# A change to a kernel

A Trainium2 kernel in raw Bass for eight cores. Each change is traced through the code before it is run; then its result is given, and at the end why.

## The inputs

The reference program's inputs, by name, type and shape, before any split over the cores:

~~~text
L0_attn_x: float32 [2, 4096, 2048]
L0_attn_w_dq: float32 [2048, 128]
L0_attn_gamma_q: float32 [128]
L0_attn_w_uq: float32 [128, 2048]
L0_attn_w_dkv: float32 [2048, 192]
L0_attn_gamma_kv: float32 [128]
L0_attn_w_ukv: float32 [128, 1280]
L0_attn_w_o: float32 [4096, 2048]
L0_ffn_w_up: float32 [4096, 2048]
L0_ffn_w_down: float32 [2048, 4096]
~~~

## The kernel

This version passes the check below. Parts that the changes do not touch are left out, as marked.

~~~python
import contextlib
import numpy as np
import ml_dtypes
import concourse.bass as bass
import concourse.mybir as mybir
from concourse.bass_utils import run_bass_kernel_spmd
F32 = mybir.dt.float32
BF16 = mybir.dt.bfloat16
FP16 = mybir.dt.float16
I32 = mybir.dt.int32
I16 = mybir.dt.int16
AF = mybir.ActivationFunctionType
# ... lines 13 to 15 left out
B, S, D = 2, 4096, 2048
H, NKV = 16, 4
# ... lines 18 to 23 left out
P = 128
NCH = 8
OWN = 8
# ... lines 27 to 29 left out
class Counts:
    def __init__(self, at=None):
        self.known = at
        self.at = {}
        self.n = {}
    def up(self, sem, *name, by=1):
        self.n[sem] = self.n.get(sem, 0) + by
# ... lines 37 to 42 left out
    def now(self, sem):
        return self.n.get(sem, 0)
# ... lines 45 to 50 left out
def attention_pairs():
    pairs = []
    for i in range(OWN):
        for g in range(NKV):
# ... lines 55 to 57 left out
            for kt in range(0, 4 * i, 2):
                runs.append(([(kt, 0, 0, 512), (kt + 1, 0, 512, 512)], False))
            for r, (tiles, diag) in enumerate(runs):
                pairs.append(Pair(n, tiles, diag, r == 0, r == len(runs) - 1))
    return pairs
PAIRS = attention_pairs()
# ... lines 64 to 68 left out
    while _at in SUM_AT or PAIRS[_at].diag:
        _at += 1
    SUM_AT[_at] = _k
STREAM = [("x", k) for k in range(32)]
for k in range(16):
    STREAM += [("wo", 2 * k), ("ws", 3 * k), ("wo", 2 * k + 1), ("ws", 3 * k + 1), ("ws", 3 * k + 2)]
# ... lines 75 to 82 stand in the diff
for _p, _it in enumerate(STREAM):
    _s = _p % 5 if _p < N5 else (0, 1, 2, 5)[(_p - N5) % 4]
    SLOT[_it], PRIOR[_it] = _s, _user[_s]
    _uses[_s] += 1
    _user[_s] = _it
    LAND[_it] = 16 * _uses[_s]
RING_END = {s: [it for it in STREAM[:N5] if SLOT[it] == s][-1] for s in (3, 4)}
# ... lines 90 to 94 left out
def _write(c):
    nc = bass.Bass("TRN2", target_bir_lowering=False,
                   detect_race_conditions=False)
    def din(name, shape, dtype=F32):
        return nc.dram_tensor(name, list(shape), dtype,
                              kind="ExternalInput").ap()
    x_pc = din("x_pc", (32, P, D))
    x_own = din("x_own", (OWN * P, D))
# ... lines 103 to 111 left out
    out_own = nc.dram_tensor("out_own", [OWN * P, D], F32,
# ... lines 113 to 118 left out
    with top:
# ... lines 120 to 124 left out
        def at(name, cols, dtype, off, rows=P):
            return nc.alloc_sbuf_tensor_at(name, [rows, cols], dtype, offset=off)
# ... lines 127 to 131 left out
        R_I = region(16384)
        R_S = region(4096)
        Q4 = [at(f"q4_{i}", D, BF16, R_Q + 4096 * i) for i in range(OWN)]
        ring = [at(f"ring{i}", D, F32, R_R + 8192 * i) for i in range(3)]
        ring += [at(f"ring{i + 3}", D, F32, R_Y + 8192 * i) for i in range(2)]
        ring += [at("ring5", D, F32, R_I)]
# ... lines 138 to 165 left out
        ksq = at("ksq", D, BF16, R_I)
        qsq = at("qsq", D, BF16, R_I + 4096)
        wuqf = at("wuqf", D, F32, R_I + 8192)
        wuvf = at("wuvf", 8 * CKV, F32, R_W)
        Wp = [at(f"wp{h}", D, BF16, R_W + 4096 * h) for h in range(H)]
        wob = [at(f"wob{i}", D, BF16, R_I + 4096 * ((i + 2) % 4)) for i in range(4)]
# ... lines 172 to 177 left out
        def dg_of(n):
            return dgE if n < 4 else dg[n % 2]
        hT = at("hT", 32 * 1024, BF16, R_W)
        hTi = at("hTi", 32 * 1024, I16, R_W)
        hmx = at("hmx", 1024, F32, R_I + 8192)
        idenf = at("idenf", P, F32, R_I + 12288)
# ... lines 184 to 190 stand in the diff
        wq = [at(f"wq{i}", D, BF16, R_K + 4096 * i) for i in range(8)]
        rl = [at(f"rl{i}", 512, F32, R_S + 2048 * i) for i in range(2)]
        def small(name, cols, dtype=F32):
            nbytes = cols * (2 if dtype == BF16 else 4)
            return at(name, cols, dtype, region((nbytes + 31) // 32 * 32))
        constb = small("constb", NCB, BF16)
        iden, selb = constb[:, 0:P], constb[:, 160:292]
        onesb = small("onesb", P, BF16)
        onesf = small("onesf", P)
        wsum = small("wsum", NPC)
        wt = small("wt", 4)
        km = small("km", 8)
        qm = small("qm", 8)
        kmx = small("kmx", 1)
        rt = small("rt", 8)
        bounds_at = region(256)
        ex, negB = at("ex", 32, F32, bounds_at), at("negB", 32, F32, bounds_at + 128)
        iden16 = at("iden16", P, FP16, bounds_at)
        rec = small("rec", 12)
        supv, rsupv, sdnv, rsdnv = small("supv", 1), small("rsupv", 1), small("sdnv", 1), small("rsdnv", 1)
        sq1, sq127, srow2 = small("sq1", OWN), small("sq127", OWN), small("srow2", OWN)
# ... lines 212 to 217 stand in the diff
        assert end[0] <= nc.sbuf_usable_end, end[0] - nc.sbuf_usable_end
        ps = top.enter_context(nc.psum_tensor("ps", [P, 4096], F32))
        psb = ps.bitcast(BF16)
        psh = ps.bitcast(FP16)
        def bank(b):
            return ps[:, b * 512:(b + 1) * 512]
# ... lines 224 to 232 left out
        xres_landed = [sem(f"xres_landed{t}") for t in range(OWN)]
        spilled = [sem(f"x1_spilled{t}") for t in range(4)]
        res_landed = [sem(f"res_landed{t}") for t in range(4)]
        out_stored = sem("out_stored")
        pe1, dve1, act1, pool1 = sem("pe_kv"), sem("dve_kv"), sem("act_kv"), sem("pool_kv")
        pe2, dve2, act2, pool2 = sem("pe_att"), sem("dve_att"), sem("act_att"), sem("pool_att")
        pe3, dve3, act3 = sem("pe_out"), sem("dve_out"), sem("act_out")
        pe4_, dve4_, act4_, pool4_ = sem("ffn_pe"), sem("ffn_dve"), sem("ffn_act"), sem("ffn_pool")
        NCONST = 2 * 16
        FEW, EARLY = 5, 8
        BOUNDS = ((0, FEW), (FEW, OWN))
# ... lines 244 to 249 left out
            return 6 if n < 4 else 7
        SUMS_AT, SPREAD_AT = {}, {}
        for n_ in range(32):
            k_ = LAST_OF[n_] + 2 if n_ >= 4 else EARLY + 3 * n_
            SUMS_AT.setdefault(k_, []).append(n_)
# ... lines 255 to 262 stand in the diff
                        yield q, half
        UP_BANK = ((4, 5, 0, 1), (2, 3, 6, 7))
        TURN_BANK, SCALE_BANK = (5, 3), (4, 6)
        DOWN_BANK = ((5, 0, 1, 2, 3, 7, 4, 5),) + ((0, 1, 2, 6, 3, 7, 4, 5),) * 3
        def consumed(e, item):
# ... lines 268 to 270 left out
            elif kind == "wo":
                e.wait_ge(pool2, c("pool2", "wo", k))
            elif kind == "ws" and k < 48:
                e.wait_ge(dve2, c("dve2", "ws", k))
            elif kind == "ws":
# ... lines 276 to 280 left out
        with nc.Block() as blk:
            @blk.sync
            def _(s):
                sources = {"x": x_pc, "wo": wo_pc, "ws": w_pc, "wf": w_pc}
# ... lines 285 to 289 left out
                def residual(t):
                    s.dma_start(out=y1[t][:], in_=x_own[t * P:(t + 1) * P, :]).then_inc(xres_landed[t], 16)
                s.dma_start(out=wdkvf[:], in_=wdkv_t).then_inc(wdkv_landed, 16)
                s.dma_start(out=wdqf[:], in_=wdq_t).then_inc(wdq_landed, 16)
                for item in STREAM[:N5]:
# ... lines 295 to 298 left out
                    elif item == ("x", 4):
# ... lines 300 to 302 left out
                residual(0)
                residual(1)
                for item in STREAM[N5:N5 + 2]:
                    piece(item)
                s.wait_ge(pe2, c("pe2", "pv", len(PAIRS) - 1))
                s.wait_ge(pe2, c("pe2", "wunit", 63))
                residual(2)
                residual(3)
                for item in STREAM[N5 + 2:N5 + 6]:
# ... lines 312 to 323 stand in the diff
                    landed(p, ("x", n))
                    if n >= 4:
                        p.wait_ge(pe1, c("pe1", "x", n - 4))
                    src = ring[SLOT[("x", n)]]
                    p.tensor_copy(ap3(xo[n % 4], 0, [[512, P], [P, 4], [32, 4], [1, 32]]),
# ... lines 329 to 332 left out
                def ksquare(r):
# ... lines 334 to 337 left out
                    p.tensor_tensor(ksq[:], k_, k_, op=ALU.mult).then_inc(pool1, 1)
                    c.up("pool1", "ksq", r)
                def qsquare(r):
# ... lines 341 to 343 left out
                    p.tensor_tensor(qsq[:], Q4[r][:], Q4[r][:], op=ALU.mult).then_inc(pool1, 1)
# ... lines 345 to 351 left out
                p.tensor_tensor(w3, w3, ap3(constf, 2, [[NCF, P], [0, 8], [1, P]]), op=ALU.mult).then_inc(pool1, 1)
# ... lines 353 to 357 left out
                p.tensor_tensor(ap3(wuvb, 0, [[1024, P], [P, 8], [1, P]]), w3,
                                ap3(gw0, 0, [[8, P], [1, 8], [0, P]]), op=ALU.subtract).then_inc(pool1, 1)
# ... lines 360 to 363 left out
                for n in range(32):
                    landed(p, ("wo", n))
                    if n >= 4:
                        p.wait_ge(pe2, c("pe2", "wunit", 4 * ((n - 4) // 2) + 3))
                    elif n == 2:
                        p.wait_ge(pe1, c("pe1", "qn", NCH - 1))
                    p.tensor_copy(wob[n % 4][:], ring[SLOT[("wo", n)]][:]).then_inc(pool2, 1)
                    c.up("pool2", "wo", n)
                def clip(n):
                    if n >= 8:
# ... lines 374 to 391 stand in the diff
            def _(e):
                def main(r, k):
                    at0 = (r % 2) * 1024
                    if r == 0 and k == 0:
                        e.wait_ge(dve1, c("dve1", "wdkv"))
# ... lines 397 to 414 left out
                def turn(r):
# ... lines 416 to 420 left out
                    for j in range(4):
                        e.transpose(bankb(4)[:, j * P:(j + 1) * P], zt[:, (4 * r + j) * P:(4 * r + j + 1) * P], iden)
                    o_ = 2 * ((r % 2) * 1024 + 896)
                    e.transpose(psb[:, o_:o_ + P], cqb[:], iden)
                    for j in range(4):
                        i = e.transpose(psb[64:128, 4 * 1024 + 512 + j * P:4 * 1024 + 512 + (j + 1) * P],
                                        krb[:, j * 64:(j + 1) * 64], iden)
# ... lines 428 to 450 left out
                def qturn(r):
                    e.wait_ge(dve1, c("dve1", "qrope", r))
                    e.wait_ge(act1, c("act1", "uq", r, 2))
                    for h in range(H):
                        i = e.transpose(bankb(5 + h // 8)[:, h % 8 * P:(h % 8 + 1) * P], qtok[:, h * P:(h + 1) * P], iden)
# ... lines 456 to 465 left out
                def qnorm(r):
# ... lines 467 to 469 left out
                    elif r == 6:
# ... lines 471 to 500 left out
                def scores(k):
                    p_ = PAIRS[k]
                    i_, g = p_.n // 4, p_.n % 4
# ... lines 504 to 506 left out
                    elif k == 1:
# ... lines 508 to 512 left out
                    for kt, j, o_, w in p_.tiles:
# ... lines 514 to 518 left out
                        i = e.matmul(ps[:, at0 + o_:at0 + o_ + w], Kf[:, ko:ko + P], rhs, start=True, stop=not p_.diag)
                        if p_.diag:
                            i = e.matmul(ap3(ps, at0 + o_, [[4096, P], [w // 4, 4], [1, 32]]), iden,
                                         ap3(constb, P, [[NCB, P], [0, 4], [1, 32]]), start=False, stop=True)
                    i.then_inc(pe2, 1)
                    c.up("pe2", "s", k)
                def values(k):
                    p_ = PAIRS[k]
                    e.wait_ge(act2, c("act2", "exp", k))
                    if p_.first and p_.n >= 6:
                        e.wait_ge(dve2, c("dve2", "o", p_.n - 2))
                    elif p_.first and p_.n == 5:
                        e.wait_ge(dve1, c("dve1", "qT", 7))
                    elif p_.first and p_.n == 4:
                        e.wait_ge(dve1, c("dve1", "qred", 6))
                    elif p_.first and p_.n >= 1:
                        e.wait_ge(dve2, c("dve2", "o", p_.n - 1))
                    elif p_.first:
                        e.wait_ge(pool1, c("pool1", "z"))
                    ob = slot_bank(p_.n) * 512
                    for a, (kt, j, o_, w) in enumerate(p_.tiles):
                        dst = ap3(ps, ob + 32 * j, [[4096, P], [P, 4], [1, P - 32 * j]]) if j else ps[:, ob:ob + 512]
                        i = e.matmul(dst, zt[:, kt * P:(kt + 1) * P], E[k % 3][:, o_:o_ + w],
                                     start=p_.first and a == 0, stop=p_.last and a == 1)
                    i.then_inc(pe2, 1)
                    c.up("pe2", "pv", k)
                def unit(u):
# ... lines 546 to 556 left out
                    i.then_inc(pe2, 1)
                    c.up("pe2", "wunit", u)
                def sums(n):
# ... lines 560 to 562 left out
                    elif n:
# ... lines 564 to 569 left out
                    i.then_inc(pe2, 1)
                    c.up("pe2", "l", n)
                def spread(n):
                    e.wait_ge(dve2, c("dve2", "dg", n))
                    e.matmul(bank(norm_bank(n)), onesb[:], dg_of(n)[:], start=True, stop=True).then_inc(pe2, 1)
                    c.up("pe2", "bc", n)
# ... lines 576 to 605 left out
                for k in range(EARLY, NP_ + 5):
# ... lines 607 to 612 left out
                    elif k == 25:
# ... lines 614 to 616 left out
                    for n in SPREAD_AT.get(k, ()):
                        spread(n)
                    for n in SUMS_AT.get(k, ()):
# ... lines 620 to 622 left out
                def out(t, k):
                    if t:
                        e.wait_ge(dve3, c("dve3", "y", t - 1, k))
                    elif k == 0:
# ... lines 627 to 634 left out
                def xturn(t):
                    e.wait_ge(dve3, c("dve3", "xq", t))
                    if t:
                        e.wait_ge(dve3, c("dve3", "xT", t - 1))
                        e.wait_ge(act3, c("act3", "xT", t - 1))
                    else:
                        e.wait_ge(dve3, c("dve3", "su"))
                    for half in range(2):
                        for b in range(8):
                            dc = half * 8 + b
                            i = e.transpose(bankh(6 + half)[:, b * P:(b + 1) * P], xq[t][:, dc * P:(dc + 1) * P], iden16[:])
                        i.then_inc(pe3, 1)
                        c.up("pe3", "xT", t, half)
                for t in range(OWN):
                    for k in range(4):
                        out(t, k)
                        if t == 0 and k == 0:
                            e.wait_ge(dve3, c("dve3", "wtu"))
                            e.matmul(bank(7)[:, 0:2], onesf[:], wt[:, 0:2], start=True, stop=True).then_inc(pe3, 1)
# ... lines 654 to 659 stand in the diff
                        e.wait_ge(dve4_, c("dve", "h", ic - 1, b, half))
                    else:
                        e.wait_ge(dve3, c("dve3", "xT", 4 * half + 3))
                        e.wait_ge(act3, c("act3", "xT", 4 * half + 3))
                        if bnk < 4:
                            e.wait_ge(dve3, c("dve3", "y", 7, bnk))
                        elif bnk == 7:
                            e.wait_ge(dve4_, c("dve", "sd"))
                    last = b == 3 and half == 1
                    for k in range(16):
# ... lines 670 to 672 left out
                        i = e.matmul(bank(bnk), wq[n % 8][:, k % 4 * 512 + b * P:k % 4 * 512 + (b + 1) * P],
                                     ap3(xqA, half * 4 * D + k * P, [[OWN * D, P], [D, 4], [1, P]]),
# ... lines 675 to 680 left out
                        elif ic == 7 and k == 8 and (b, half) == (1, 1):
# ... lines 682 to 686 left out
                def turn_largest(half):
                    e.wait_ge(dve4_, c("dve", "hmx", half))
                    e.wait_ge(dve4_, c("dve", "h", 7, 1, half))
                    for j in range(4):
                        i = e.matmul(bank(TURN_BANK[half])[:, j * P:(j + 1) * P],
                                     hmx[:, half * 512 + j * P:half * 512 + (j + 1) * P], idenf[:], start=True, stop=True)
                    i.then_inc(pe4_, 1)
                    c.up("pe", "turn", half)
                def spread_scale(half):
                    e.wait_ge(dve4_, c("dve", "hscale", half))
                    e.wait_ge(dve4_, c("dve", "h", 7, 2 * half, half))
                    for j in range(4):
                        i = e.matmul(bank(SCALE_BANK[half])[:, j * P:(j + 1) * P],
                                     ap3(sc, 24 + 4 * half + j, [[48, P], [0, P]]), idenf[:], start=True, stop=True)
                    i.then_inc(pe4_, 1)
                    c.up("pe", "scale", half)
                def down_first(half):
                    for k in range(32):
# ... lines 705 to 707 left out
                        if k % 2 == 0:
                            e.wait_ge(act4_, c("act", "conv", half, k // 2))
                        for q in range(4 * half, 4 * half + 4):
                            if k == 0:
                                if q == 0:
                                    e.wait_ge(dve4_, c("dve", "turned", 0))
                                elif q == 3:
                                    e.wait_ge(dve4_, c("dve", "h", 7, 0, 1))
                                elif q == 4:
                                    e.wait_ge(dve4_, c("dve", "turned", 1))
                                elif q == 5:
                                    e.wait_ge(dve4_, c("dve", "h", 7, 3, 1))
                                elif q == 6:
                                    e.wait_ge(dve4_, c("dve", "round", 0, 15))
                                elif q == 7:
                                    e.wait_ge(dve4_, c("dve", "y", 0, 0))
# ... lines 724 to 736 left out
                        elif half == 0 and k == 23:
                            spread_scale(1)
                def down(oc, q, half):
                    if half == 0:
                        if oc > 1:
                            e.wait_ge(dve4_, c("dve", "y", oc - 1, q))
                        elif q == 3:
                            e.wait_ge(dve4_, c("dve", "round", 1, 15))
                        else:
                            e.wait_ge(dve4_, c("dve", "y", 0, q + 1 if q < 3 else q))
# ... lines 747 to 757 left out
                    if q < 7:
                        i.then_inc(pe4_, 1)
                        c.up("pe")
                    c.at[("pe", "down", oc, q, half)] = c.now("pe")
                for ic in range(8):
# ... lines 763 to 771 stand in the diff
                                e.wait_ge(act3, c("act3", "xT", 7))
                                e.matmul(bank(7)[:, 0:2], onesf[:], wt[:, 2:4], start=True, stop=True).then_inc(pe4_, 1)
                                c.up("pe", "sd")
                down_first(0)
                down_first(1)
# ... lines 777 to 780 left out
            def _(v):
# ... lines 782 to 791 left out
                done1(v.tensor_scalar(wukb[:], constf[:, 130:386], constf[:, 0:1], None, op0=ALU.mult))
                def wuq_scaled():
                    v.wait_ge(wuq_landed, 16)
                    done1(v.tensor_scalar(wuqb[:], wuqf[:], constf[:, 1:2], None, op0=ALU.mult))
                def norm(r):
# ... lines 797 to 814 left out
                    for odd in range(2):
                        here = ap3(ps, at0 + P + odd, [[4096, P], [512, 2], [192, 2], [2, 32]])
                        done1(v.tensor_tensor(ap3(kt1, odd, half), here,
                                              ap3(rk, 0, [[256, P], [64, 2], [32, 2], [1, 32]]), op=ALU.mult))
                        done1(v.tensor_tensor(ap3(kt2, 1 - odd, half), here,
                                              ap3(rk, 128, [[256, P], [64, 2], [32, 2], [1, 32]]), op=ALU.mult))
# ... lines 821 to 823 left out
                    for odd in range(2):
                        these = [[256, P], [2, P]]
                        done1(v.tensor_tensor(ap3(krb, odd, these), ap3(kt1, odd, these), ap3(kt2, odd, these),
                                              op=ALU.add if odd else ALU.subtract), *(("krope", r) if odd else ()))
# ... lines 828 to 830 left out
                    for k, o_ in enumerate(spots):
                        dst = zt[:, (4 * r + k) * P:(4 * r + k + 1) * P] if k < 4 else cqb[:]
                        done1(v.tensor_scalar(dst, ps[:, o_:o_ + P], mvA[:, 2 * k:2 * k + 1], mvA[:, 2 * k + 1:2 * k + 2],
                                              op0=ALU.subtract, op1=ALU.mult), *(("z", r) if k == 4 else ()))
# ... lines 835 to 845 left out
                def qrope(r):
                    v.wait_ge(pe1, c("pe1", "uq", r))
                    C_ = ap3(constf, 386 + r * 64, [[NCF, P], [0, H], [1, 32]])
                    done1(v.tensor_tensor(ap3(qt1, 0, [[512, P], [32, H], [1, 32]]),
                                          ap3(ps, 7 * 512, [[4096, P], [32, H], [1, 32]]), C_, op=ALU.mult))
                    for odd in range(2):
                        done1(v.tensor_tensor(ap3(qt2, odd, [[512, P], [32, H], [2, 16]]),
                                              ap3(ps, 7 * 512 + 1 - odd, [[4096, P], [32, H], [2, 16]]),
                                              ap3(constf, 386 + r * 64 + 32 + odd, [[NCF, P], [0, H], [2, 16]]), op=ALU.mult))
# ... lines 855 to 869 left out
                def bound_of(b):
# ... lines 871 to 874 left out
                    done1(v.tensor_scalar(rt[0:4, lo:hi], qm[0:4, lo:hi], kmx[0:4, 0:1], None, op0=ALU.mult), "kq2", b)
                def bound_rows(b):
                    lo, hi = BOUNDS[b]
                    v.wait_ge(act1, c("act1", "root", b))
                    done1(v.tensor_tensor(ap3(ex, 4 * lo, [[32, 4], [4, hi - lo], [1, 4]]),
                                          ap3(rt, lo, [[8, 4], [1, hi - lo], [0, 4]]),
                                          ap3(constb, 0, [[NCB, 4], [0, hi - lo], [1, 4]]), op=ALU.mult), "bound", b)
                def bound_spread(b):
                    lo, hi = BOUNDS[b]
                    v.wait_ge(pe1, c("pe1", "bound", b))
                    done1(v.tensor_scalar(negB[:, 4 * lo:4 * hi], bank(BOUND_BANK[b])[:, 4 * lo:4 * hi], -CSC, None,
                                          op0=ALU.mult), "negB", b)
# ... lines 887 to 908 left out
                def unnormed(n):
                    v.wait_ge(pe2, c("pe2", "pv", LAST_OF[n]))
                    if n >= 6:
                        v.wait_ge(pe2, c("pe2", "l", n - 2))
                        v.wait_ge(dve2, c("dve2", "ot", n - 2))
                    done2(v.tensor_copy(ob_of(n)[:], bank(slot_bank(n))), "o", n)
                def weigh(n):
                    r0 = n % 2 * 4 if n >= 4 else 8
                    last = n - 2 if n >= 6 else n - 1
                    v.wait_ge(pe2, c("pe2", "l", n))
# ... lines 919 to 922 left out
                    if n not in (0, 4, 5):
                        v.wait_ge(pe2, c("pe2", "bc", last))
                    done2(v.tensor_tensor(ap3(dg_of(n), 0, [[512, P], [P, 4], [1, P]]),
                                          ap3(constb, 0, [[NCB, P], [0, 4], [1, P]]),
                                          ap3(rec, r0, [[12, P], [1, 4], [0, P]]), op=ALU.mult), "dg", n)
                def normed(n):
                    v.wait_ge(pe2, c("pe2", "bc", n))
                    v.wait_ge(dve2, c("dve2", "o", n))
                    done2(v.tensor_tensor(Q4[n // 4][:, n % 4 * 512:(n % 4 + 1) * 512], ob_of(n)[:], bank(norm_bank(n)),
                                          op=ALU.mult), "ot", n)
                def wunit(u):
                    v.wait_ge(pe2, c("pe2", "wunit", u))
# ... lines 935 to 949 left out
                for k in range(EARLY, len(PAIRS) + 5):
# ... lines 951 to 953 left out
                    elif k == 24:
                        bound_rows(1)
                    elif k == 27:
# ... lines 957 to 959 left out
                    for n in SPREAD_AT.get(k, ()):
                        normed(n)
                    for n in SUMS_AT.get(k, ()):
                        weigh(n)
                    if k - 1 in UNIT_AT:
                        wunit(UNIT_AT[k - 1])
                    if k in SUM_AT:
                        wsums(SUM_AT[k])
                def done3(ins, *name):
                    ins.then_inc(dve3, 1)
                    c.up("dve3", *name)
                def own3():
                    v.wait_ge(dve3, c.now("dve3"))
                def done(ins, *name):
                    ins.then_inc(dve4_, 1)
                    c.up("dve", *name)
                def scale(out, k, dn, own):
# ... lines 977 to 980 left out
                def wint(n):
                    landed(v, ("wf", n))
                    s_ = SLOT[("wf", n)]
                    done(v.tensor_scalar(ringi[s_][:], ring[s_][:], (rsupv if n < 32 else rsdnv)[:], None, op0=ALU.mult),
                         "wint", n)
                def wmean(which, s, rs, dn, own, *name):
                    dn(v.tensor_scalar(s[:], bank(7)[:, 0:1], 1.0 / float(IFF * D), float(EPS), op0=ALU.mult, op1=ALU.max))
# ... lines 988 to 990 left out
                def xcopy(t):
                    v.wait_ge(pe3, c("pe3", "xT", t, 0))
                    done3(v.tensor_scalar(xqT[t][:, 0:1024], bankh(6), 1536.0, None, op0=ALU.subtract), "xT", t)
                v.wait_ge(dve2, c.now("dve2"))
                done3(v.memset(wt[:], 0.0))
# ... lines 996 to 1009 stand in the diff
                        own3()
                        done3(v.bn_stats(bst1[:, t * 24 + k * 6:t * 24 + k * 6 + 6], cols))
                        if t == 0 and k == 1:
                            v.wait_ge(pe3, c("pe3", "su"))
                            wmean("su", supv, rsupv, done3, own3, "su")
                        if k == 1 and t >= 2:
                            xcopy(t - 2)
                    own3()
                    m_, r_ = mv1[:, 2 * t:2 * t + 1], mv1[:, 2 * t + 1:2 * t + 2]
                    done3(v.bn_aggr(mv1[:, 2 * t:2 * t + 2], bst1[:, t * 24:t * 24 + 24]))
                    own3()
                    done3(v.tensor_scalar(r_, r_, float(EPS), None, op0=ALU.add), "var", t)
                    v.wait_ge(act3, c("act3", "rstd", t))
                    done3(v.tensor_scalar(y1[t][:], y1[t][:], m_, r_, op0=ALU.subtract, op1=ALU.mult), "x1", t)
                    own3()
                    done3(v.tensor_reduce(sc[:, 32 + t:33 + t], y1[t][:], axis=AX.X, op=ALU.max, apply_absolute_value=True))
                    own3()
                    scale(sc[:, 32 + t:33 + t], t, done3, own3)
                    done3(v.tensor_scalar(sc[:, 16 + t:17 + t], sc[:, 16 + t:17 + t], 127.0, None, op0=ALU.mult))
                    own3()
# ... lines 1030 to 1037 stand in the diff
                done3(v.tensor_scalar(sq127[:], sq1[:], 127.0, None, op0=ALU.mult))
                v.wait_ge(act3, c("act3", "ws", 63))
                done3(v.tensor_reduce(wt[:, 2:3], wsum[:, 32:64], axis=AX.X, op=ALU.add), "wtd")
                own3()
                def own():
                    v.wait_ge(dve4_, c.now("dve"))
                def square(ic, b, half):
                    v.wait_ge(act4_, c("act", "relu", ic, b, half))
                    bnk = bank(UP_BANK[half][b])
# ... lines 1047 to 1053 stand in the diff
                    done(v.tensor_tensor(hT[:, k:k + 512], bnk, rl[(half * 4 + b) % 2][:], op=ALU.mult), "h", ic, b, half)
                def factors(half):
                    rows = slice(4 * half, 4 * half + 4)
                    big, step, factor = (sc[:, o_ + 4 * half:o_ + 4 * half + 4] for o_ in (40, 8, 24))
                    v.wait_ge(pe4_, c("pe", "turn", half))
                    done(v.tensor_reduce(big, ap3(ps, TURN_BANK[half] * 512, [[4096, P], [P, 4], [1, P]]), axis=AX.X, op=ALU.max),
                         "turned", half)
                    own()
                    done(v.tensor_tensor(step, big, big, op=ALU.mult))
                    own()
                    done(v.tensor_tensor(step, step, sq1[:, rows], op=ALU.mult))
                    own()
                    done(v.tensor_scalar(step, step, float(EPS), None, op0=ALU.max))
                    own()
                    done(v.reciprocal(factor, step))
                    own()
                    done(v.tensor_tensor(factor, factor, sq127[:, rows], op=ALU.mult), "hscale", half)
                    done(v.tensor_scalar(srow2[:, rows], step, sdnv[:], 1.0 / 127.0, op0=ALU.mult, op1=ALU.mult))
                def hround(half, k):
                    if k == 0:
                        v.wait_ge(pe4_, c("pe", "scale", half))
# ... lines 1075 to 1077 left out
                    done(v.tensor_tensor(ap3(hTi, at0, spot), ap3(hT, at0, spot),
                                         ap3(ps, SCALE_BANK[half] * 512, [[4096, P], [0, 2], [1, 512]]), op=ALU.mult),
                         "round", half, k)
                def down(oc, q):
                    v.wait_ge(pe4_, c("pe", "down", oc, q, 1))
                    if oc == 0 and q >= 4:
                        v.wait_ge(res_landed[q - 4], 16)
                    cols = y2[q][:, oc * 512:(oc + 1) * 512]
                    done(v.scalar_tensor_tensor(cols, bank(DOWN_BANK[oc][q]), srow2[:, q:q + 1], cols, op0=ALU.mult, op1=ALU.add),
# ... lines 1087 to 1093 stand in the diff
                for ic in range(8):
                    for j in range(8):
                        for n in wint_at.get((ic, j), ()):
                            wint(n)
# ... lines 1098 to 1106 stand in the diff
                            wmean("sd", sdnv, rsdnv, done, own, "sd")
                        elif (ic, j) == (7, 4):
                            hround(0, 0)
                        elif (ic, j) == (7, 5):
                            hround(0, 1)
                            hround(0, 2)
                        elif (ic, j) == (7, 6):
                            hround(0, 3)
                            wint(37)
                for k in range(4, 16):
                    hround(0, k)
                    if k == 5:
                        wint(38)
                    elif k == 7:
                        wint(39)
                    elif k == 9:
# ... lines 1123 to 1128 left out
                for k in range(9, 16):
                    if k < 13:
                        wint(31 + k)
# ... lines 1132 to 1134 left out
                for oc in range(4):
                    for q in range(OWN):
                        if oc or q >= 4:
                            down(oc, q)
                        for n in wint_after.get((oc, q), ()):
                            wint(n)
                        if oc == 3:
                            own()
                            done(v.bn_aggr(mv[:, q * 2:q * 2 + 2], bst[:, q * 24:q * 24 + 24]))
                            own()
                            done(v.tensor_scalar(mv[:, q * 2 + 1:q * 2 + 2], mv[:, q * 2 + 1:q * 2 + 2], float(EPS), None,
# ... lines 1146 to 1153 stand in the diff
                    ins.then_inc(act1, 1)
                    c.up("act1", *name)
                def table(r):
                    if r >= 2:
                        a.wait_ge(dve1, c("dve1", "krope", r - 2))
                    a.dma_start(out=rkt[r % 2][:], in_=ropeK[r]).then_inc(rk_landed[r % 2], 16)
# ... lines 1160 to 1163 left out
                def rstd(r):
# ... lines 1165 to 1168 left out
                    done1(a.activation(var, var, AF.Exp, scale=-0.5), "rstd", r)
# ... lines 1170 to 1197 left out
                def root(b):
# ... lines 1199 to 1202 left out
                    done1(a.activation(rt[0:4, lo:hi], rt[0:4, lo:hi], AF.Exp, scale=0.5), "root", b)
# ... lines 1204 to 1218 left out
                def exps(k):
                    p_ = PAIRS[k]
                    if p_.first and p_.n in (0, 4 * FEW):
                        a.wait_ge(dve1, c("dve1", "negB", 1 if p_.n else 0))
                    a.wait_ge(pe2, c("pe2", "s", k))
                    if k >= 3:
                        a.wait_ge(pe2, c("pe2", "pv", k - 3))
                    at0 = 1536 if k < EARLY and k % 2 else k % 2 * 1024
                    a.activation(E[k % 3][:, 0:p_.width], ps[:, at0:at0 + p_.width], AF.Exp, scale=CSC,
                                 bias=negB[:, p_.n:p_.n + 1]).then_inc(act2, 1)
# ... lines 1229 to 1244 left out
                def done3(ins, *name):
                    ins.then_inc(act3, 1)
                    c.up("act3", *name)
                def wsums(k):
                    item = ("ws", k)
                    landed(a, item)
                    done3(a.activation(ring[SLOT[item]][:], ring[SLOT[item]][:], AF.Abs, accum_out=wsum[:, k:k + 1]), "ws", k)
# ... lines 1252 to 1263 stand in the diff
                    a.wait_ge(act3, c.now("act3"))
                    done3(a.activation(r_, r_, AF.Exp, scale=-0.5), "rstd", t)
                    for k in rest.get(t, ()):
                        wsums(k)
                    if t >= 4:
                        a.wait_ge(dve3, c("dve3", "x1", t))
                        a.dma_start(out=x1_dram[(t - 4) * P:(t - 3) * P, :], in_=y1[t][:]).then_inc(spilled[t - 4], 16)
                def done(ins, *name):
                    ins.then_inc(act4_, 1)
                    c.up("act", *name)
                def relu(ic, b, half):
                    k = half * 4 + b
                    a.wait_ge(pe4_, c("pe", "up", ic, b, half))
                    if k >= 2 or ic:
                        a.wait_ge(dve4_, c("dve", "h", ic if k >= 2 else ic - 1, (k - 2) % 4, (k - 2) % 8 // 4))
                    done(a.activation(rl[k % 2][:], bank(UP_BANK[half][b]), AF.Relu), "relu", ic, b, half)
                def hconvert(half, k):
                    a.wait_ge(dve4_, c("dve", "round", half, k))
                    at0 = k * 2048 + half * 512
                    spot = [[32 * 1024, P], [1024, 2], [1, 512]]
                    done(a.activation(ap3(hT, at0, spot), ap3(hTi, at0, spot), AF.Copy), "conv", half, k)
                def reload(t):
                    a.wait_ge(pe4_, c("pe", "up", 7, 3, t // 2))
                    a.wait_ge(spilled[t], 16)
                    a.dma_start(out=y2[4 + t][:], in_=x1_dram[t * P:(t + 1) * P, :]).then_inc(res_landed[t], 16)
# ... lines 1289 to 1297 stand in the diff
                            reload(1)
                        elif (ic, j) == (7, 5):
                            hconvert(0, 0)
                            hconvert(0, 1)
                        elif (ic, j) == (7, 6):
# ... lines 1303 to 1306 left out
                    for k in range(0 if half else 3, 16):
                        hconvert(half, k)
                for q in range(OWN):
                    var = mv[:, q * 2 + 1:q * 2 + 2]
                    a.wait_ge(dve4_, c("dve", "mv", q))
# ... lines 1312 to 1317 stand in the diff
def _host_inputs(inputs, core):
    s, cc = core // 4, core % 4
    xs = np.asarray(inputs["L0_attn_x"], dtype=np.float32)[s]
    w_dq = np.asarray(inputs["L0_attn_w_dq"], dtype=np.float32)
    w_dkv = np.asarray(inputs["L0_attn_w_dkv"], dtype=np.float32)
# ... lines 1323 to 1335 left out
    cols = np.concatenate([96 * np.arange(H)[:, None] + 32 * k + np.arange(32)[None, :] for k in range(3)]
# ... lines 1337 to 1353 left out
    tq = np.stack([Cq[own], Sq[own]]).reshape(2, OWN, P, QR).transpose(2, 1, 0, 3).reshape(P, OWN * 64)
# ... lines 1355 to 1358 left out
    return {
        "x_pc": x_pc,
        "x_own": np.ascontiguousarray(xs[own]),
        "wdq_t": np.ascontiguousarray(w_dq.reshape(16, P, CQ).transpose(1, 0, 2).reshape(P, 16 * CQ)),
        "wdkv_t": np.ascontiguousarray(w_dkv.reshape(16, P, CKV + KR).transpose(1, 0, 2).reshape(P, 16 * (CKV + KR))),
        "wuq_p": np.ascontiguousarray(w_uq[:, cols]),
# ... lines 1365 to 1373 left out
def kernel(**inputs):
# ... lines 1375 to 1378 left out
    for c in range(8):
        s, cc = c // 4, c % 4
        out[s][_own_rows(cc)] = np.asarray(res.results[c]["out_own"])
    return out
~~~

## The check

Each version is built for the chip and then run in the instruction-level simulator with its race detector on. The run must end, and the outputs must be finite and agree with the reference within bounds. A version can fail by a data race, a semaphore race, a deadlock, NaN or inf, wrong values, a read of memory that it has not written, or a refusal by the build. The simulator fills memory that was never written with NaN and refuses most reads of bytes that still belong to an earlier tile. The race detector takes semaphore waits and drains, with what follows from them, as order. Queue order serves between TensorE's matmuls and transposes, except in the row-tile case below; on another engine it does not order a compute instruction's write after an earlier compute instruction's read, whatever the distance. It also counts as data races, when nothing orders them, two engines on one PSUM bank and 32-partition quadrant, reads included; two matmuls from different row tiles of one tiling mode into one bank and quadrant; and two Pool instructions in which different Q7 cores both read or both write the same 16 partitions, the cores being counted from each operand's start partition. A wait on an engine's compute instruction covers its earlier compute instructions. Most reads of SBUF or PSUM bytes last written under another tensor's name are refused, padding included.

## Change 1, to the kernel above

~~~diff
--- before.py
+++ after.py
@@ -75,8 +75,8 @@
 N5 = len(STREAM)
 for k in range(48, 64):
     STREAM.append(("ws", k))
-    if k in (53, 56, 59, 62):
-        STREAM.append(("wf", (k - 53) // 3))
+    if k in (51, 54, 57, 60):
+        STREAM.append(("wf", (k - 51) // 3))
 STREAM += [("wf", k) for k in range(4, NPC)]
 SLOT, LAND, PRIOR = {}, {}, {}
 _uses, _user = [0] * 6, [None] * 6
@@ -184,7 +184,7 @@
         y2 = [at(f"y2_{t}", D, F32, R_Y + 8192 * t) for t in range(4)]
         y2 += [at(f"y2_{t + 4}", D, F32, R_Q + 8192 * t) for t in range(4)]
         yt = [at(f"yt{i}", D, F32, R_K + 16384 + 8192 * i) for i in range(2)]
-        y1 = y2[0:4] + [yt[t % 2] for t in range(4)]
+        y1 = y2[0:4] + [yt[0], yt[1], at("y1_6", D, F32, R_I + 8192), yt[0]]
         xqA = at("xqA", OWN * D, BF16, R_Q)
         xqT = [xqA[:, t * D:(t + 1) * D] for t in range(OWN)]
         xq = [at(f"xq{t}", D, FP16, R_Q + 4096 * t) for t in range(OWN)]
@@ -212,6 +212,7 @@
         dn1536 = small("dn1536", 1)
         sc = small("sc", 48)
         mv = small("mv", OWN * 2)
+        off7 = small("off7", 1)
         mv1 = small("mv1", OWN * 2)
         bst = small("bst", OWN * 24)
         bst1 = bst
@@ -255,8 +256,9 @@
             SPREAD_AT.setdefault(k_ + 2, []).append(n_)
         def order(oc):
             if oc == 3:
-                for p_ in range(4):
+                for p_ in range(3):
                     yield from ((2 * p_, 0), (2 * p_ + 1, 0), (2 * p_, 1), (2 * p_ + 1, 1))
+                yield from ((6, 0), (6, 1), (7, 0), (7, 1))
             else:
                 for half in range(2):
                     for q in range(OWN):
@@ -312,12 +314,17 @@
                     piece(item)
                 residual(4)
                 residual(5)
+                residual(6)
                 for item in STREAM[N5 + 6:]:
                     piece(item)
-                for t in range(OWN):
+                for t in range(OWN - 1):
                     s.wait_ge(dve4_, c("dve", "out", t))
                     s.dma_start(out=out_own[t * P:(t + 1) * P, :], in_=y2[t][:]).then_inc(out_stored, 16)
-                s.wait_ge(out_stored, 16 * OWN)
+                for k in range(2):
+                    s.wait_ge(dve4_, c("dve", "out7", k))
+                    s.dma_start(out=out_own[7 * P:8 * P, k * 512:(k + 1) * 512], in_=y2[7][:, k * 512:(k + 1) * 512]
+                                ).then_inc(out_stored, 16)
+                s.wait_ge(out_stored, 16 * (OWN + 3))
             @blk.gpsimd
             def _(p):
                 for n in range(32):
@@ -374,18 +381,17 @@
                         p.wait_ge(pe4_, c("pe", "w", n - 8))
                     elif n == 4:
                         p.wait_ge(dve3, c("dve3", "xq", 7))
-                        p.wait_ge(spilled[2], 16)
+                        p.wait_ge(spilled[1], 16)
                         p.wait_ge(spilled[3], 16)
                     p.wait_ge(dve4_, c("dve", "wint", n))
                     p.tensor_scalar(wq[n % 8][:], ringi[SLOT[("wf", n)]][:], 1.0, -1.0,
                                     op0=ALU.min, op1=ALU.max).then_inc(pool4_, 1)
                     c.up("pool", "wq", n)
-                for t in range(2, 6):
-                    clip(t - 2)
-                    if t >= 4:
-                        p.wait_ge(spilled[t - 4], 16)
-                        p.dma_start(out=y1[t + 2][:], in_=x_own[(t + 2) * P:(t + 3) * P, :]
-                                    ).then_inc(xres_landed[t + 2], 16)
+                for n in range(4):
+                    clip(n)
+                p.wait_ge(spilled[0], 16)
+                p.wait_ge(dve3, c("dve3", "xq", 4))
+                p.dma_start(out=y1[7][:], in_=x_own[7 * P:8 * P, :]).then_inc(xres_landed[7], 16)
                 for n in range(4, NPC):
                     clip(n)
             @blk.tensor
@@ -654,6 +660,8 @@
                             c.up("pe3", "su")
                         if k == 0 and t >= 2:
                             xturn(t - 2)
+                        elif k == 2 and t == 7:
+                            xturn(6)
                 def up(ic, b, half):
                     bnk = UP_BANK[half][b]
                     if ic:
@@ -763,9 +771,7 @@
                     for half in range(2):
                         for b in range(4):
                             up(ic, b, half)
-                            if ic == 0 and half == 0 and b == 0:
-                                xturn(6)
-                            elif ic == 0 and half == 0 and b == 2:
+                            if ic == 0 and half == 0 and b == 2:
                                 xturn(7)
                             elif ic == 0 and half == 1 and b == 1:
                                 e.wait_ge(dve3, c("dve3", "wtd"))
@@ -996,14 +1002,13 @@
                 done3(v.memset(dn1536[:], -1536.0))
                 v.wait_ge(act2, c("act2", "exp", len(PAIRS) - 1))
                 done3(v.tensor_copy(iden16[:], iden), "iden16")
-                v.wait_ge(pe2, c("pe2", "wunit", 63))
-                done3(v.tensor_copy(idenf[:], iden))
-                done3(v.memset(hmx[:], 0.0))
                 own3()
                 done3(v.tensor_reduce(wt[:, 0:1], wsum[:, 0:32], axis=AX.X, op=ALU.add), "wtu")
                 for t in range(OWN):
                     for k in range(4):
                         cols = y1[t][:, k * 512:(k + 1) * 512]
+                        if t == 7 and k == 3:
+                            xcopy(6)
                         v.wait_ge(pe3, c("pe3", "out", t, k))
                         v.wait_ge(xres_landed[t], 16)
                         done3(v.tensor_tensor(cols, bank(k), cols, op=ALU.add), "y", t, k)
@@ -1030,8 +1035,8 @@
                     done3(v.tensor_scalar(xq[t][:], y1[t][:], sc[:, 16 + t:17 + t], 1536.0, op0=ALU.mult, op1=ALU.add),
                           "xq", t)
                     done3(v.tensor_scalar(sq1[:, t:t + 1], sc[:, t:t + 1], supv[:], 1.0 / 127.0, op0=ALU.mult, op1=ALU.mult))
-                    for n in {2: (0,), 3: (1,), 4: (2,), 5: (3,)}.get(t, ()):
-                        wint(n)
+                    if 1 <= t <= 6:
+                        wint(t - 1)
                 own3()
                 done3(v.tensor_tensor(sq1[:], sq1[:], sq1[:], op=ALU.mult))
                 own3()
@@ -1047,7 +1052,10 @@
                     so_far = hmx[:, half * 512:(half + 1) * 512]
                     if ic or b:
                         v.wait_ge(dve4_, c("dve", "hmx", ic, b - 1, half) if b else c("dve", "hmx", ic - 1, 3, half))
-                    done(v.tensor_tensor(so_far, bnk, so_far, op=ALU.max), "hmx", ic, b, half)
+                        done(v.tensor_tensor(so_far, bnk, so_far, op=ALU.max), "hmx", ic, b, half)
+                    else:
+                        v.wait_ge(spilled[2], 16)
+                        done(v.tensor_scalar(so_far, bnk, 0.0, None, op0=ALU.max), "hmx", ic, b, half)
                     if (ic, b) == (7, 3):
                         c.at[("dve", "hmx", half)] = c.now("dve")
                     k = (ic * 4 + b) * 1024 + half * 512
@@ -1087,7 +1095,7 @@
                          "y", oc, q)
                     own()
                     done(v.bn_stats(bst[:, q * 24 + oc * 6:q * 24 + oc * 6 + 6], cols))
-                wint_at = {(0, 0): (4, 5), (0, 1): (6,), (0, 2): (7,), (7, 0): (32, 33), (7, 1): (34,), (7, 2): (35,), (7, 3): (36,)}
+                wint_at = {(0, 1): (6,), (0, 3): (7,), (7, 0): (32, 33), (7, 1): (34,), (7, 2): (35,), (7, 3): (36,)}
                 for ic in range(1, 7):
                     for k in range(4):
                         wint_at[ic, 2 * k] = (4 * (ic + 1) + k,)
@@ -1098,9 +1106,9 @@
                         if (ic, j) == (7, 4):
                             factors(0)
                         square(ic, j % 4, j // 4)
-                        if ic == 0 and j == 0:
-                            xcopy(6)
-                        elif ic == 0 and j == 2:
+                        if (ic, j) == (1, 0):
+                            done(v.tensor_copy(idenf[:], iden))
+                        if ic == 0 and j == 2:
                             xcopy(7)
                         elif ic == 0 and j == 5:
                             v.wait_ge(pe4_, c("pe", "sd"))
@@ -1146,8 +1154,12 @@
                                                  op0=ALU.add), "mv", q)
                             v.wait_ge(act4_, c("act", "rstd", q))
                             own()
-                            done(v.tensor_scalar(y2[q][:], y2[q][:], mv[:, q * 2:q * 2 + 1], mv[:, q * 2 + 1:q * 2 + 2],
-                                                 op0=ALU.subtract, op1=ALU.mult), "out", q)
+                            if q == 7:
+                                done(v.tensor_scalar(off7[:], mv[:, 14:15], mv[:, 15:16], -1.0, op0=ALU.mult, op1=ALU.mult), "off7")
+                            for k in range(2 if q == 7 else 1):
+                                cols = y2[q][:, k * 512:(k + 1) * 512] if q == 7 else y2[q][:]
+                                done(v.tensor_scalar(cols, cols, mv[:, q * 2:q * 2 + 1], mv[:, q * 2 + 1:q * 2 + 2],
+                                                     op0=ALU.subtract, op1=ALU.mult), *(("out7", k) if q == 7 else ("out", q)))
             @blk.scalar
             def _(a):
                 def done1(ins, *name):
@@ -1252,12 +1264,14 @@
                 def xcopy(t):
                     a.wait_ge(pe3, c("pe3", "xT", t, 1))
                     done3(a.activation(xqT[t][:, 1024:2048], bankh(7), AF.Identity, bias=dn1536[:]), "xT", t)
-                rest = {-1: (48, 49), 0: (50, 51, 52), 1: (53, 54), 2: (55,), 3: (56, 57), 4: (58, 59), 5: (60, 61, 62), 6: (63,)}
+                rest = {-1: (48, 49), 0: (50, 51, 52), 1: (53, 54), 2: (55, 56, 57), 3: (58, 59, 60), 4: (61, 62, 63)}
                 for k in rest[-1]:
                     wsums(k)
                 for t in range(OWN):
                     if t >= 2:
                         xcopy(t - 2)
+                    if t == 7:
+                        xcopy(6)
                     r_ = mv1[:, 2 * t + 1:2 * t + 2]
                     a.wait_ge(dve3, c("dve3", "var", t))
                     done3(a.activation(r_, r_, AF.Ln))
@@ -1289,9 +1303,7 @@
                 for ic in range(8):
                     for j in range(8):
                         relu(ic, j % 4, j // 4)
-                        if ic == 0 and j == 0:
-                            xcopy(6)
-                        elif ic == 0 and j == 2:
+                        if ic == 0 and j == 2:
                             xcopy(7)
                         elif (ic, j) == (7, 4):
                             reload(0)
@@ -1312,6 +1324,14 @@
                     done(a.activation(var, var, AF.Ln))
                     a.wait_ge(act4_, c.now("act"))
                     done(a.activation(var, var, AF.Exp, scale=-0.5), "rstd", q)
+                a.wait_ge(dve4_, c("dve", "off7"))
+                for k in range(2, 4):
+                    cols = y2[7][:, k * 512:(k + 1) * 512]
+                    done(a.activation(cols, cols, AF.Identity, scale=mv[:, 15:16], bias=off7[:]), "out7", k)
+                for k in range(2, 4):
+                    a.wait_ge(act4_, c("act", "out7", k))
+                    a.dma_start(out=out_own[7 * P:8 * P, k * 512:(k + 1) * 512], in_=y2[7][:, k * 512:(k + 1) * 512]
+                                ).then_inc(out_stored, 16)
     return nc
 def _own_rows(cc):
     return (512 * np.arange(OWN)[:, None] + 4 * np.arange(P)[None, :] + cc).reshape(-1)
~~~

### Trace

1. Hunks in diff order.
   - Stream: wf 0..3 now follow ws 51, 54, 57, 60.
   - `y1[6]` becomes a new tensor `y1_6` at R_I+8192 (8192 bytes), and `y1[7]` becomes `yt[0]`.
   - `off7`, one fp32 column, is added.
   - `order(3)` ends (6,0),(6,1),(7,0),(7,1).
   - SP gains `residual(6)`, stores rows 0..6 whole and two quarters of row 7, and its final count changes.
   - Pool: clips 0..3, then one DMA into `y1[7]`; `clip(4)` waits on spilled[1] and spilled[3].
   - PE: `xturn(6)` moves to t=7, k=2.
   - DVE: the wunit-63 wait, the idenf copy and the hmx memset leave; `xcopy(6)` moves before y(7,3); wint 0..5 run at t=1..6; hmx's first use is a write; idenf is copied at (1,0); row 7's output is split.
   - ACT: `rest` changes, `xcopy(6)` moves to t=7, and ACT writes and stores quarters 2 and 3 of row 7.

2. Stream slots. N5 = 32+32+48 = 112. From there, slots go 0,1,2,5: ws48→0, ws49→1, ws50→2, ws51→5, wf0→0, ws52→1, ws53→2, ws54→5, wf1→0, ws55→1, ws56→2, ws57→5, wf2→0, ws58→1, ws59→2, ws60→5, wf3→0, ws61→1, ws62→2, ws63→5, wf4→0, wf5→1, wf6→2, wf7→5. SLOT, PRIOR and LAND are recomputed from the list. The first use of slot 5 is still ws51, behind `s.wait_ge(pe2, c("pe2", "wunit", 63))`. The waits for a "wf" or late "ws" item inside `consumed` are left out; below they are taken as the natural consumers, clip and ACT's wsums.

3. Can SP, ACT, DVE and Pool wait in a circle?
   - wint(0), DVE t=1: wf0 needs ws48, which ACT does in `rest[-1]`.
   - wint(1), t=2: wf1 follows ws53 and ws54 (prior ws50, ws51, ACT t=0) and needs clip(0), so wint(0).
   - ACT's tail at t=2 (ws 55..57) needs wf1 issued, hence wint(0) of t=1. DVE t=1 needs only rstd 1.
   - wint(2), t=3: wf2 follows ws55..57, whose priors 52..54 were done by ACT t≤1, and needs clip(1).
   - ACT's tail at t=3 needs wf2 issued, so wint(1) at t=2, which needs only rstd 2.
   - wint(3), t=4: ws58..60 need ws55..57, done in ACT's t=2 tail.
   - ACT's tail at t=4 needs wf3 issued, so wint(2) at t=3.
   - wint(4), t=5: wf4 needs clip(3) and ws61..63 issued (priors 58..60, ACT t=3).
   - wint(5), t=6: wf5's prior is ws61, ACT t=4.
   
   Each arrow points backwards in t.

4. Pool's `y1[7]` DMA follows clip(3), which needs wint(3) at t=4. It then waits on spilled[0] (ACT t=4) and xq 4. DVE's `xres_landed[7]` wait is at t=7, so no cycle. The bytes are `yt[0]`, last held by y1[4]: its store is covered by spilled[0] and DVE's reads by `c("dve3", "xq", 4)`. Both rows use one tensor, so no foreign name arises.

5. wq 4..7 overlay R_K+16384..32768. wq4 and wq5 cover `yt[0]`, last held by y1[7]; wq6 and wq7 cover `yt[1]`, last held by y1[5]. `spilled[3]`, `spilled[1]` and xq 7 in `clip(4)` match that exactly. clip(0) now follows t=1; DVE had waited for out(1,k) on PE before that wint, so PE's earlier readers of R_K have ended.

6. `y1_6` covers wob0 (R_I+8192), wob1 (R_I+12288), wuqf, hmx and idenf. ring5 ends at R_I+8192, so there is no overlap with it. Is wob still being read when `residual(6)` writes? SP waited on wunit 63, the last PE reader. That also carries Pool's wob writes, since PE consumed them. All 2048 columns land under `y1_6` before DVE's `v.wait_ge(xres_landed[t], 16)`.

7. Handing those bytes to hmx. DVE's first write is `tensor_scalar(so_far, bnk, 0.0, None, op0=ALU.max)` after `v.wait_ge(spilled[2], 16)`; t=6 spills to index 2, so the DMA read has ended. DVE's own read of y1[6] for xq 6 also precedes this write, and queue order would not serve. The `own3()` calls in t=7 and after the loop wait past xq 6. Both halves write all 512 columns, so the removed memset is not missed: max(bank, 0) is what max with a zeroed hmx gave. Closed.

8. idenf is written at (1,0), after the same spilled[2] wait, and its readers `turn_largest` and `spread_scale` wait on DVE counts from ic 7. A wait covers earlier DVE instructions. The removed wunit-63 wait guarded idenf's old place; later DVE work waits on pe3 "out", later in PE's queue. The wt reduction still has `own3()` after the memset.

9. xturn(6). PE order at t=7: out(7,0), xturn(5), out(7,1), out(7,2), xturn(6), out(7,3). xturn(6) needs xT 5 from DVE (t=7, k=1, after y(7,1)) and from ACT (start of t=7), plus xq 6. DVE waits for xT 6 just before y(7,3); PE needs only y(6,3) for out(7,3). ACT takes xT 6 before var 7, whose producer comes later. No circle. Banks 6 and 7 are released to xturn(7) by the xT 6 waits on both engines. xturn(7), the two xcopy(7) and "sd" stay where they were. DVE writes columns 0..1023 of xqT[6] after half 0 and ACT 1024..2047 after half 1, matching which half reads them.

10. Remaining wints: 6 at (0,1) and 7 at (0,3), needing wf6 and wf7 (priors ws62, ws63, done by ACT t=4). 8 at (1,0) needs clip(4), whose waits end with ACT t=7. rsupv is ready: wmean at t=0 with `own3()` before t=1's wint.

11. order(3). Banks `(0, 1, 2, 6, 3, 7, 4, 5)` are distinct, so (6,0),(6,1) back to back opens no shared group. q=7 is still the last user in either half. oc 3 needs eight pieces in eight wq slots and the order already reaches half 1 at its third entry. Lines 747 to 757 are left out; the printed wait is on y(2,q), already queued on DVE before oc 3.

12. Row 7's output. `off7` = mean·rstd·(−1), with a pointer scalar and an immediate, a form also used for sq1. ACT computes rstd·y + off7, the same value as (y − mean)·rstd. Is mv[15] ordered before ACT reads it as `scale`? ACT wrote it; DVE waited on rstd 7 and then made off7; ACT waits off7, so yes. The same wait covers down(3,7) and its bn_stats read. The Trainium skill allows scale and bias to be per-partition pointers. DVE writes columns 0..1023 and ACT 1024..2047, disjoint. Each store waits for its quarter.

13. out_stored: 7 + 2 + 2 = 11 stores, 176, equal to 16·(8+3). The only wait needs every increment, so no subset can meet it. off7 adds one 32-byte region; the total cannot be formed from the printed lines, but the growth is small.

14. Nothing found fails. The riskiest new access is hmx's first write over `y1_6`, closed by `v.wait_ge(spilled[2], 16)` with the `own3()` calls. The left-out `consumed` branches, lines 747 to 757 and the space margin leave some doubt. The forecast is a pass.

Verdict before the run: it passes the check (chance of passing: 88 in 100).

### Result

The version passed the check. It also gave the right result on a Trainium2 chip.

## Why change 1 passed

A near version failed with a data race:

~~~text
RaceCondition: Single-core race (core 0)
WRITE(yt1_140) without proper synchronization with prior op READ(yt1_140) which is DVE instruction #626, but this WRITE is only synchronized with DVE instructions through #621. The current op is SDMA packets on SWDGE queue 0 (qPoolDynamic) engines 0,1,2,3,4,5,6,7,8,9,10,11,12,13,14,15 (#1 on engine 0).
[cut]
~~~

From that version to this one (the hunks that bear on the fault; 4 others are left out):

~~~diff
--- before.py
+++ after.py
@@ -185,5 +185,5 @@
         y2 += [at(f"y2_{t + 4}", D, F32, R_Q + 8192 * t) for t in range(4)]
         yt = [at(f"yt{i}", D, F32, R_K + 16384 + 8192 * i) for i in range(2)]
-        y1 = y2[0:4] + [yt[t % 2] for t in range(4)]
+        y1 = y2[0:4] + [yt[0], yt[1], at("y1_6", D, F32, R_I + 8192), yt[0]]
         xqA = at("xqA", OWN * D, BF16, R_Q)
         xqT = [xqA[:, t * D:(t + 1) * D] for t in range(OWN)]
@@ -315,4 +315,5 @@
                 residual(4)
                 residual(5)
+                residual(6)
                 for item in STREAM[N5 + 6:]:
                     piece(item)
@@ -389,8 +390,7 @@
                 for n in range(4):
                     clip(n)
-                for t in range(4, 6):
-                    p.wait_ge(spilled[t - 4], 16)
-                    p.dma_start(out=y1[t + 2][:], in_=x_own[(t + 2) * P:(t + 3) * P, :]
-                                ).then_inc(xres_landed[t + 2], 16)
+                p.wait_ge(spilled[0], 16)
+                p.wait_ge(dve3, c("dve3", "xq", 4))
+                p.dma_start(out=y1[7][:], in_=x_own[7 * P:8 * P, :]).then_inc(xres_landed[7], 16)
                 for n in range(4, NPC):
                     clip(n)
~~~

The easiest place to break is the last residual row, which lands in a reused buffer. Here `y1[7]` is `yt[0]`, last held by `y1[4]`, and Pool's DMA overwrites it. Two kinds of earlier reader must end first: the spill DMA of row 4, and DVE's own reads of `y1[4]`, the last printed one being the `tensor_scalar` that makes `xq[4]`. The spill starts after "x1" of row 4, which precedes that read, so `p.wait_ge(spilled[0], 16)` says nothing about it. `p.wait_ge(dve3, c("dve3", "xq", 4))` names it directly. In this version `clip(3)` already covers it too: it waits for `wint(3)`, which DVE queues after `xq[4]` at t=4.

After clips 0 to 3, the near version added only `p.wait_ge(spilled[t - 4], 16)` before each of two DMAs, into `yt[0]` and `yt[1]`. Its message names a write of `yt1` on qPoolDynamic, ordered through DVE #621 while DVE #626 read the tile. That is row 7 over row 5, since `y1[7]` is the only row that Pool's DMAs put in `yt[1]` and `y1[5]` held it before: #621 fits the x1 write and #626 the `xq` read, though the message names neither. The rule, from the message, is that a write needs order after every earlier read.

This version drops the DMA into `yt[1]`, puts row 6 in `y1_6`, loaded by SP, and adds the DVE wait for `yt[0]`. Dropping that DMA is what removes the reported race; the DVE wait states an order that `clip(3)` already gives. The new tile's own handover, to `hmx`, is held by `v.wait_ge(spilled[2], 16)` and the `own3()` calls.

The trace in hindsight. The forecast was right. Step 4 decided it: it gave `spilled[0]` to the store and `c("dve3", "xq", 4)` to DVE's reads, the two parts that the near version's run shows to be separate. The wait of `clip(3)` on `wint(3)`, which step 4 names only as a dependency, also covers DVE's reads of `y1[4]`. Step 7 closed the other reuse, `y1_6` to `hmx`. Recounted: N5 is 112, the slots in step 2 hold, and 7 + 2 + 2 stores make 11, or 176, in step 13. Step 2 rested on left-out branches of `consumed`, step 11 on left-out lines of `down`, and step 13 could not form the space total. The pass settles these for the simulator, and the chip run separately gave the right result.

To carry over. When a DMA refills a reused tile after a spill, check that its waits cover the compute engine's last read as well as the spill, since the spill may start before that read.
